# A change to a kernel

A Trainium2 kernel in raw Bass. Each change is traced through the code before it is run; then its result is given, and at the end why.

## The kernel

This version passes the check below. Parts that the changes do not touch are left out, as marked.

~~~python
from contextlib import ExitStack
import concourse.bass as bass
from concourse import mybir
F32 = mybir.dt.float32
I32 = mybir.dt.int32
BF16 = mybir.dt.bfloat16
U32 = mybir.dt.uint32
F32R = mybir.dt.float32r
ALU = mybir.AluOpType
ACT = mybir.ActivationFunctionType
AX = mybir.AxisListType
P = 128
BIG = 1.0e30
EPS = 1e-5
SLOPE = 0.2
def build(nc, x, src, dst, gW, att_src, att_dst, g_bias, gW_res, ln1_g, ln1_b, ln2_g, ln2_b,
          f_w1, f_b1, f_w2, f_b2, Wr, br, ln_g, ln_b, W1, b1, W2, b2, out):
    N, D = x.shape
    HEADS, HD = att_src.shape
# ... lines 20 to 22 left out
    MC = HID // P
    NT = -(-N // P)
    NB = -(-NT // 4)
    EB = 256
    NEB = dst.shape[0] // EB
    WIN = NT + 1
    GS = 8
    NG = -(-(NEB + NT - 1) // GS)
    NSTEP = NG * GS
    NK = -(-NSTEP // P)
    GT = 2 * GS
    HC = HD + 1
    AGG = HEADS * HC
    ROW = AGG + HEADS
    WROW = ROW + HEADS
# ... lines 38 to 40 left out
    CAP = -(-N // SLOT) * SLOT + SLOT
    XROW = D + 1 + E
    NGB = 4
    ctx = ExitStack()
    with ctx:
        pe, dve, act, pool, sp = nc.tensor, nc.vector, nc.scalar, nc.gpsimd, nc.sync
        def sem(name):
            return ctx.enter_context(nc.semaphore(name))
        def dram(name, shape, dt=F32):
            return nc.dram_tensor(name, shape, dt, kind="Internal").ap()
# ... lines 51 to 59 left out
        def rows_of(b):
            return slice(4 * b * P, (4 * b + tiles_of(b)) * P)
        node_table = dram("node_table", [NT * P, ROW])
# ... lines 63 to 68 stand in the diff
        WSZ = KC * HID
        PIECE = 512
        NPIECE = 2 * WSZ // PIECE
        split_w = dram("split_w", [E, 2, 2, P, WSZ])
        bank = [ctx.enter_context(nc.psum_tensor(f"bank{i}", [P, 512], F32)) for i in range(8)]
        def keep(name, shape, dt=F32):
# ... lines 75 to 82 stand in the diff
                     for i in range(2)]
        filled = keep("filled", [P, E])
        wr_sb = keep("wr_sb", [P, KC, E])
# ... lines 86 to 92 left out
        win_mem = keep("win_mem", [P, WIN * WROW])
        win = cut(win_mem, 0, WIN, WROW)
# ... lines 95 to 111 stand in the diff
        o += 2 * KC * 512
        res_st = [part(o + i * 4 * D, 4, D) for i in range(2)]
# ... lines 114 to 118 left out
        att = part(o, 2, D)
        att_tmp = part(o + 2 * D, D)
        bias_b = part(o + 3 * D, D)
# ... lines 122 to 130 stand in the diff
        first_w = part(PB0 + 400, NEB)
        iota_b = part(PB0 + 800, 400).bitcast(I32)
        le = part(PB0 + 1200, NEB)
        rows_i = part(PB0 + 1600, NK, EB).bitcast(I32)
# ... lines 135 to 166 stand in the diff
            return middle.enter_context(nc.sbuf_tensor(name, shape, dt))
# ... lines 168 to 201 left out
        def sb3(name, shape, dt=F32):
            return late.enter_context(nc.sbuf_tensor(name, shape, dt))
# ... lines 204 to 230 left out
        pool_const, dve_const, dve_step, act_step, pool_step = (
            sem(n) for n in ("pool_const", "dve_const", "dve_step", "act_step", "pool_step"))
        x_loaded = [sem(f"x_loaded{i}") for i in range(3)]
        win_set = sem("win_set")
# ... lines 235 to 237 left out
        h_made, h_kept, r_made, res_added = sem("h_made"), sem("h_kept"), sem("r_made"), sem("res_added")
# ... lines 239 to 242 left out
        rows_gathered, new_ready, last_ready = sem("rows_gathered"), sem("new_ready"), sem("last_ready")
        steps_stored = sem("steps_stored")
# ... lines 245 to 261 stand in the diff
            for k in range(KC):
# ... lines 263 to 298 left out
        def step(ins):
            ins.then_inc(dve_step, 1)
            dve_steps[0] += 1
            return dve_steps[0]
# ... lines 303 to 312 left out
        def normalize(j, to, xt, which):
            _, mv, rstd = norm_bufs[which]
            return dve.tensor_scalar(to, xt, mv[:, j, 0:1], rstd[:, j:j + 1], ALU.subtract, ALU.mult)
        def inverse_root(n, which):
            _, mv, rstd = norm_bufs[which]
            return pool.tensor_tensor(rstd[:, 0:n], mv[:, 0:n, 1], neg_half[:, 0:n], ALU.pow)
# ... lines 319 to 327 stand in the diff
                    t = step(dve.tensor_tensor(att_tmp, Wc[:, k, 0:D], att[:, s, :], ALU.mult))
# ... lines 329 to 379 left out
        def nodes_pool():
            pool.memset(ident[:, :], 0.0).then_inc(pool_const, 1)
            pool.memset(ones[:, :], 1.0).then_inc(pool_const, 1)
            pool.memset(neg_half[:, :], -0.5).then_inc(pool_const, 1)
            pool.wait_ge(pool_const, 1)
            pool.affine_select(out=ident[:, :], in_=ident[:, :], compare_op=ALU.not_equal,
# ... lines 386 to 391 stand in the diff
                    for s in range(2):
# ... lines 393 to 395 left out
        def nodes_pe():
            for i in range(NB + 2):
# ... lines 398 to 417 left out
                        ins.then_inc(r_made, 1)
# ... lines 419 to 425 stand in the diff
                        if i - 1 in COLS:
                            pe.wait_ge(cols_copied, 2 * NK * (COLS.index(i - 1) + 1) - 1 + k)
# ... lines 428 to 431 left out
        def nodes_act():
            for i in range(NB + 2):
# ... lines 434 to 443 left out
                if 1 <= i <= NB:
# ... lines 445 to 449 left out
                    for k in range(KC):
                        act.wait_ge(x_turned, KC * b + k + 1)
                        act.activation(xnT[b % 2][:, k, 0:n * P], bank[k][:, 0:n * P], ACT.Identity,
                                       scale=g1[:, 0, k:k + 1], bias=g1[:, 1, k:k + 1]).then_inc(xnT_ready, 1)
# ... lines 454 to 456 left out
        def prep_sp(i):
# ... lines 458 to 460 left out
            if i == 2:
                with nc.allow_non_contiguous_dma(reason="one element per step"):
                    sp.wait_ge(steps_located, 2)
# ... lines 464 to 470 stand in the diff
                sp.wait_ge(last_ready, 1)
                sp.dma_start(step_last.rearrange("(c p) e -> p c e", p=P), rows_n).then_inc(steps_stored, 16)
        def prep_pool(i):
# ... lines 474 to 476 left out
            if i == 4:
                pool.wait_ge(steps_located, 1)
                for c in range(NK):
                    at = bass.IndirectOffsetOnAxis(ap=tk_i[:, c:c + 1], axis=0)
                    pool.indirect_dma_start(rows_i[:, c, :], None, dst_rows, at).then_inc(rows_gathered, 16)
                    pool.indirect_dma_start(rows_s[:, c, :].bitcast(I32), None, src_rows, at).then_inc(rows_gathered, 16)
# ... lines 483 to 489 stand in the diff
                    pe.wait_ge(last_ready, 1)
                else:
                    pe.wait_ge(src_as_float, 1)
                for q in range(NK * 2):
# ... lines 494 to 498 left out
                    else:
                        pe.wait_ge(cols_copied, 2 * NK * COLS.index(i) + q - 1)
                    source = {6: src_f[:, c, j * P:(j + 1) * P], 7: rows_d[:, c, 1 + j * P:1 + (j + 1) * P],
                              9: rows_n[:, c, j * P:(j + 1) * P]}[i]
                    pe.transpose(bank[bk][:, 0:P], source, ident[:, :]).then_inc(cols_turned, 1)
# ... lines 504 to 510 stand in the diff
                dve.wait_ge(dve_step, t)
# ... lines 512 to 537 left out
            if i == 3:
                wr = win_row[:, :].rearrange("o (g k) -> o g k", k=GS)
                dve.wait_ge(prep_loaded, 32)
# ... lines 541 to 546 stand in the diff
                    t = step(dve.tensor_tensor(win_word[:, :], win_word[:, :], win_delta[:, :, k], ALU.bitwise_or))
                    dve.wait_ge(dve_step, t)
            if i == 5:
# ... lines 550 to 552 left out
                for c in range(NK):
# ... lines 554 to 559 stand in the diff
                dve.tensor_scalar(rows_n, rows_n, -BIG, None, ALU.mult).then_inc(new_ready, 1)
            if i in COLS:
                target = {6: src_col, 7: dst_col, 9: last_col}[i]
                for q in range(NK * 2):
                    c, j, bk = q // 2, q % 2, q % 2
# ... lines 565 to 583 stand in the diff
            return range(N_PIECES * g // (NG - 2), N_PIECES * (g + 1) // (NG - 2)) if 0 <= g < NG - 2 else range(0)
# ... lines 585 to 587 left out
        def load_piece(i):
            e, which, q = piece_at(i)
            columns = (HID, D)[which]
            whole, part = (1, columns // PIECE) if columns >= PIECE else (PIECE // columns, 1)
            at, width = q // part * whole, min(columns, PIECE)
            if i >= 2:
                sp.wait_ge(piece_low, i - 1)
            sp.dma_start(piece_full[i % 2][:, :].rearrange("p (k c) -> p k c", k=whole),
                         W_pieces[which][e][:, at:at + whole, q % part * width:(q % part + 1) * width]).then_inc(piece_loaded[i % 2], 16)
# ... lines 597 to 620 stand in the diff
            pool.wait_ge(residual_written[0], 16 * ((NB + 1) // 2))
            pool.wait_ge(residual_written[1], 16 * (NB // 2))
            pool.wait_ge(h_kept, NT)
# ... lines 624 to 631 left out
        def edges_sp():
# ... lines 633 to 635 left out
            with nc.allow_non_contiguous_dma(reason="small vectors, one element per partition"):
# ... lines 637 to 639 left out
                for e in range(E):
# ... lines 641 to 647 stand in the diff
                for i in pieces_of(g - 1):
                    store_piece(i)
                    if i + 2 < N_PIECES:
# ... lines 651 to 866 stand in the diff
                        dve.wait_ge(cand_turned, n)
# ... lines 868 to 897 stand in the diff
        x1_written = [sem(f"x1_written{i}") for i in range(2)]
# ... lines 899 to 925 left out
        def low(eng, lo, full, hi):
            return eng.tensor_tensor(lo, full, hi.bitcast(F32), ALU.subtract)
# ... lines 928 to 1162 left out
            def v(ins):
                dve.wait_ge(dve_step, step(ins))
# ... lines 1165 to 1342 left out
        def experts_sp():
# ... lines 1344 to 1347 left out
            sp.dma_start(sums[NT * P:, :].rearrange("(p i) c -> p i c", i=2), filling[:, :, 0:D]).then_inc(filled_sp, 16)
            sp.dma_start(expert_rows[E * CAP:, :].rearrange("(p i) c -> p i c", i=2), filling).then_inc(filled_sp, 16)
# ... lines 1350 to 1356 stand in the diff
                row[j] = sp.value_load(slot_i[0:1, 1, j:j + 1], min_val=0, max_val=E * CAP)
# ... lines 1358 to 1397 left out
            def v(ins):
                dve.wait_ge(dve_step, step(ins))
# ... lines 1400 to 1610 left out
~~~

## The check

Each version is built for the chip and then run in the instruction-level simulator with its race detector on. The run must end, and the outputs must be finite and agree with the reference within bounds. A version can fail by a data race, a semaphore race, a deadlock, NaN or inf, wrong values, a read of memory that it has not written, or a refusal by the build. The simulator fills memory that was never written with NaN and refuses most reads of bytes that still belong to an earlier tile.

## Change 1, to the kernel above

~~~diff
--- before.py
+++ after.py
@@ -63,6 +63,8 @@
         residual = dram("residual", [NT * P, D])
         step_new = dram("step_new", [NK * P, EB])
         step_last = dram("step_last", [NK * P, EB])
+        step_dst = dram("step_dst", [NK * P, EB], BF16)
+        step_same = dram("step_same", [NG, HEADS, GS])
         sums = dram("sums", [NT * P + SLOT, D])
         expert_rows = dram("expert_rows", [E * CAP + SLOT, XROW])
         step_win = dram("step_win", [NK * P, 1], I32)
@@ -75,8 +77,6 @@
             return ctx.enter_context(nc.sbuf_tensor(name, shape, dt))
         ident = keep("ident", [P, P])
         iota_row = keep("iota_row", [P, P])
-        iota16 = keep("iota16", [P, P], BF16)
-        ident16 = keep("ident16", [P, P], BF16)
         ones = keep("ones", [P, P])
         neg_half = keep("neg_half", [P, 8])
         norm_bufs = [[keep(f"{name}{i}", shape) for name, shape in (("stats", [P, 4, 6]), ("mv", [P, 4, 2]), ("rstd", [P, 4]))]
@@ -95,17 +95,18 @@
         early = ExitStack()
         def sb1(name, shape, dt=F32):
             return early.enter_context(nc.sbuf_tensor(name, shape, dt))
+        NOH = 3
         OH0 = NGB * GT * ROW
-        OT0 = OH0 + 2 * GT * P
-        edge_mem = sb1("edge_mem", [P, OT0 + 2 * GT * P])
+        OT0 = OH0 + NOH * GT * P
+        DR0 = OT0 + 2 * GT * P
+        END = DR0 + GT * P
+        edge_mem = sb1("edge_mem", [P, END])
         def part(offset, *shape):
             return cut(edge_mem, offset, *shape)
-        def half_part(offset):
-            return part(offset, GT * P // 2).bitcast(BF16).rearrange("p (t n) -> p t n", n=P)
         gath = [part(i * GT * ROW, GT, ROW) for i in range(NGB)]
-        onehot = [part(OH0 + i * GT * P, GT, P) for i in range(2)]
-        onehot16 = [half_part(OT0 + i * GT * P // 2) for i in range(2)]
-        onehot_t = [half_part(OT0 + (2 + i) * GT * P // 2) for i in range(2)]
+        onehot = [part(OH0 + i * GT * P, GT, P) for i in range(NOH)]
+        onehot_t = [part(OT0 + i * GT * P, GT * P) for i in range(2)]
+        dst_row = [part(DR0 + i * GT * P // 2, GT * P // 2).bitcast(BF16) for i in range(2)]
         xs = [part(i * 4 * D, 4, D) for i in range(3)]
         o = 12 * D
         xnT = [part(o + i * KC * 512, KC, 512) for i in range(2)]
@@ -122,9 +123,9 @@
         src_col = sb1("src_col", [P, NK * P, 2], I32)
         dst_col = sb1("dst_col", [P, NK * P, 2])
         last_col = sb1("last_col", [P, NK * P, 2])
-        win_row = sb1("win_row", [1, NSTEP], I32)
-        win_delta = sb1("win_delta", [1, NG, GS], I32)
         win_word = sb1("win_word", [1, NG], I32)
+        node_id = sb1("node_id", [P, 1])
+        node_id_i = sb1("node_id_i", [P, 1], I32)
         g1 = sb1("g1", [P, 2, KC])
         PB0 = OH0
         first = part(PB0, NEB).bitcast(I32)
@@ -135,32 +136,34 @@
         rows_s = part(PB0 + 1600 + NK * EB, NK, EB)
         rows_d = part(PB0 + 1600 + 2 * NK * EB, NK, EB + 2)
         rows_n = part(PB0 + 1600 + 3 * NK * EB + 16, NK, EB)
-        assert PB0 + 1600 + 4 * NK * EB + 16 <= OT0 + 2 * GT * P
+        rows_16 = part(PB0 + 1600 + 4 * NK * EB + 16, NK * EB // 2).bitcast(BF16).rearrange("p (c e) -> p c e", e=EB)
+        o = PB0 + 1600 + 4 * NK * EB + 16 + NK * EB // 2
+        win_row, win_delta = part(o, NSTEP)[0:1, :].bitcast(I32), part(o + NSTEP, NG, GS)[0:1, :, :].bitcast(I32)
+        same_row = part(o + 2 * NSTEP, NG, GS)[0:1, :, :]
+        assert o + 3 * NSTEP <= END - P
         src_f = rows_i[:, :, :].bitcast(F32)
         count = sb1("count", [P, 4 * 5])
         kf, tf, wf = count[:, 0:NK], count[:, NK:2 * NK], count[:, 2 * NK:3 * NK]
         kcol = sb1("kcol", [P, NK], I32)
         tk_i = sb1("tk_i", [P, NK], I32)
         wk_i = sb1("wk_i", [P, NK], I32)
-        iota_i = part(OT0 + 2 * GT * P - P, P).bitcast(I32)
+        iota_i = part(END - P, P).bitcast(I32)
         seg_new = [sb1(f"seg_new{i}", [HEADS * GS, EB]) for i in range(2)]
         seg_last = [sb1(f"seg_last{i}", [HEADS * GS, EB]) for i in range(2)]
         seg_max = sb1("seg_max", [HEADS * GS, EB])
         asrc = sb1("asrc", [P, 2, GS, HEADS])
-        cand = sb1("cand", [P, 3, 2, GS, HEADS + 1], BF16)
-        cand_rest = sb1("cand_rest", [P, 2, GS, HEADS])
-        old = sb1("old", [P, GS, 2 * HEADS])
-        newm = sb1("newm", [P, GS, HEADS])
-        nodeval = sb1("nodeval", [P, GS, 2 * HEADS])
-        parts = sb1("parts", [P, 3, GS, 2 * HEADS], BF16)
-        rest = sb1("rest", [P, GS, 2 * HEADS])
-        shift0 = sb1("shift0", [P, GS, HEADS])
+        cand = sb1("cand", [P, 2, GS, HEADS + 1])
+        same = [sb1(f"same{i}", [P, HEADS * GS]) for i in range(2)]
         absent = sb1("absent", [P, GS])
-        scale = [sb1(f"scale{i}", [P, GS, HEADS]) for i in range(2)]
+        newm, topped, before, shift0 = (sb1(n, [P, HEADS * GS]) for n in ("newm", "topped", "before", "shift0"))
+        run = sb1("run", [P, 2, HEADS * GS + 1])
+        summit = sb1("summit", [P, 2, HEADS * GS])
+        nodeval = [sb1(f"nodeval{i}", [P, 2, HEADS, GS]) for i in range(2)]
+        scale = [sb1(f"scale{i}", [P, HEADS, GS]) for i in range(2)]
         score = sb1("score", [P, GT, HEADS])
         wgt = sb1("wgt", [P, GT, HEADS])
         piece_full = [sb1(f"piece_full{i}", [P, PIECE]) for i in range(2)]
-        piece_hi, piece_lo = ([sb1(f"piece_{n}{i}", [P, PIECE], F32R) for i in range(2)] for n in ("hi", "lo"))
+        piece_hi, piece_lo = (sb1(f"piece_{n}", [P, PIECE], F32R) for n in ("hi", "lo"))
         early.close()
         middle = ExitStack()
         def sb2(name, shape, dt=F32):
@@ -245,17 +248,19 @@
         cols_turned, cols_copied, src_as_float = sem("cols_turned"), sem("cols_copied"), sem("src_as_float")
         gathered = [sem(f"gathered{i}") for i in range(NGB)]
         seg_loaded = [sem(f"seg_loaded{i}") for i in range(2)]
-        oh_ready, oh_turned, oht_ready, oh_wide = sem("oh_ready"), sem("oh_turned"), sem("oht_ready"), sem("oh_wide")
-        asrc_ready, asrc_turned = sem("asrc_ready"), sem("asrc_turned")
-        scanned, masked = sem("scanned"), sem("masked")
-        cand_turned, cand_high, cand_left, cand_middle, cand_split = (
-            sem(n) for n in ("cand_turned", "cand_high", "cand_left", "cand_middle", "cand_split"))
-        maxima_made, maxima_read = sem("maxima_made"), sem("maxima_read")
-        scale_taken, scale_ready, parts_ready = sem("scale_taken"), sem("scale_ready"), sem("parts_ready")
+        rows_spread = [sem(f"rows_spread{i}") for i in range(2)]
+        oh_ready, oht_ready, asrc_ready, asrc_turned = (
+            sem(n) for n in ("oh_ready", "oht_ready", "asrc_ready", "asrc_turned"))
+        scanned, masked, cand_turned, cand_ready = (sem(n) for n in ("scanned", "masked", "cand_turned", "cand_ready"))
+        maxima_made, maxima_read, maxima_kept, nodes_taken = (
+            sem(n) for n in ("maxima_made", "maxima_read", "maxima_kept", "nodes_taken"))
+        running_ready, nodeval_ready, scale_taken, scale_ready = (
+            sem(n) for n in ("running_ready", "nodeval_ready", "scale_taken", "scale_ready"))
         edge_vals, scored, weights_ready, weighted = sem("edge_vals"), sem("scored"), sem("weights_ready"), sem("weighted")
         summed, added = sem("summed"), sem("added")
-        edge_setup = sem("edge_setup")
-        piece_loaded, piece_stored = ([sem(f"{n}{i}") for i in range(2)] for n in ("piece_loaded", "piece_stored"))
+        edge_setup, same_ready, same_stored, dst_ready = (
+            sem(n) for n in ("edge_setup", "same_ready", "same_stored", "dst_ready"))
+        piece_loaded, piece_stored = [sem(f"piece_loaded{i}") for i in range(2)], sem("piece_stored")
         piece_high, piece_low = sem("piece_high"), sem("piece_low")
         n_const = 2 * KC + 5
         def nodes_sp():
@@ -319,9 +324,8 @@
         def nodes_dve():
             dve.wait_ge(pool_const, 5)
             dve.tensor_copy(iota_row[:, :], iota_i).then_inc(dve_const, 1)
-            dve.tensor_copy(iota16[:, :], iota_i).then_inc(dve_const, 1)
-            dve.wait_ge(pool_const, 7)
-            dve.tensor_copy(ident16[:, :], ident[:, :]).then_inc(dve_const, 1)
+            dve.wait_ge(pool_const, 8)
+            dve.tensor_copy(node_id[:, :], node_id_i[:, :]).then_inc(dve_const, 1)
             dve.wait_ge(const_loaded, 16 * n_const)
             for k in range(KC):
                 for s in range(2):
@@ -386,6 +390,7 @@
                                fill=1.0, base=0, pattern=[[-1, P]], channel_multiplier=1).then_inc(pool_const, 1)
             pool.iota(iota_i, pattern=[[1, P]], base=0, channel_multiplier=0).then_inc(pool_const, 1)
             pool.iota(fill_id[:, :], pattern=[[1, 2]], base=NT * P, channel_multiplier=2).then_inc(pool_const, 1)
+            pool.iota(node_id_i[:, :], pattern=[[0, 1]], base=0, channel_multiplier=1).then_inc(pool_const, 1)
             pool.iota(slot_number[:, :], pattern=[[1, NS]], base=0, channel_multiplier=0).then_inc(pool_const, 1)
             for i in range(NB + 2):
                 if 1 <= i <= NB:
@@ -419,7 +424,7 @@
                 if 1 <= i <= NB:
                     b = i - 1
                     pe.wait_ge(normed, b + 1)
-                    pe.wait_ge(pool_const, 7)
+                    pe.wait_ge(pool_const, 8)
                     for k in range(KC):
                         if b >= 1:
                             pe.wait_ge(xnT_ready, KC * (b - 1) + k + 1)
@@ -464,7 +469,14 @@
                     sp.dma_start(step_win.rearrange("(c p) o -> p (c o)", p=P), wk_i[:, :]).then_inc(win_stored, 16)
                     sp.wait_ge(win_stored, 16)
                     sp.dma_start(win_row[:, :], step_win[0:NSTEP, :].rearrange("k o -> o k")).then_inc(prep_loaded, 16)
+            if i == 3:
+                with nc.allow_non_contiguous_dma(reason="runs of eight flags, once for each head"):
+                    sp.wait_ge(same_ready, 1)
+                    for h in range(HEADS):
+                        sp.dma_start(step_same[:, h, :].unsqueeze(0), same_row).then_inc(same_stored, 16)
             if i == 5:
+                sp.wait_ge(dst_ready, 1)
+                sp.dma_start(step_dst.rearrange("(c p) e -> p c e", p=P), rows_16).then_inc(steps_stored, 16)
                 sp.wait_ge(new_ready, 1)
                 sp.dma_start(step_new.rearrange("(c p) e -> p c e", p=P), rows_n).then_inc(steps_stored, 16)
             if i == 8:
@@ -483,7 +495,7 @@
         def prep_pe(i):
             if i == 0:
                 pe.wait_ge(firsts_ready, 1)
-                pe.wait_ge(pool_const, 7)
+                pe.wait_ge(pool_const, 8)
                 pe.matmul(bank[7][:, 0:NEB], ones[0:1, :], first_w[0:1, :], start=True, stop=True).then_inc(firsts_spread, 1)
             if i in COLS:
                 if i == 9:
@@ -504,7 +516,7 @@
         def prep_dve(i):
             if i == 0:
                 dve.wait_ge(prep_loaded, 16)
-                dve.wait_ge(pool_const, 9)
+                dve.wait_ge(pool_const, 10)
                 t = step(dve.tensor_single_scalar(first[0:1, :], first[0:1, :], 7, ALU.arith_shift_right))
                 dve.wait_ge(dve_step, t)
                 t = step(dve.tensor_scalar(first_w[0:1, :], first[0:1, :], float(NT - 1), None, ALU.min))
@@ -541,6 +553,11 @@
                 t = step(dve.tensor_tensor(win_delta[:, :, 1:GS], wr[:, :, 1:GS], wr[:, :, 0:1].to_broadcast([1, NG, GS - 1]), ALU.subtract))
                 t = step(dve.tensor_copy(win_word[:, :], wr[:, :, 0]))
                 dve.wait_ge(dve_step, t)
+                t = step(dve.tensor_tensor(same_row[:, :, 1:GS], wr[:, :, 1:GS], wr[:, :, 0:GS - 1], ALU.not_equal))
+                dve.wait_ge(dve_step, t)
+                t = step(dve.memset(same_row[:, :, 0:1], 1.0))
+                dve.wait_ge(dve_step, t)
+                dve.tensor_scalar(same_row[:, :, :], same_row[:, :, :], -BIG, None, ALU.mult).then_inc(same_ready, 1)
                 for k in range(1, GS):
                     t = step(dve.tensor_single_scalar(win_delta[:, :, k], win_delta[:, :, k], 3 + 3 * k, ALU.logical_shift_left))
                     dve.wait_ge(dve_step, t)
@@ -554,6 +571,7 @@
                     t = step(dve.tensor_scalar(rows_d[:, c, 1:EB + 1], rows_i[:, c, :], kf[:, c:c + 1], None, ALU.subtract))
                 dve.wait_ge(dve_step, t)
                 dve.tensor_copy(src_f, rows_s.bitcast(I32)).then_inc(src_as_float, 1)
+                dve.tensor_copy(rows_16, rows_d[:, :, 1:EB + 1]).then_inc(dst_ready, 1)
                 for c in range(NK):
                     t = step(dve.tensor_tensor(rows_n[:, c, :], rows_d[:, c, 1:EB + 1], rows_d[:, c, 0:EB], ALU.not_equal))
                 dve.wait_ge(dve_step, t)
@@ -565,19 +583,15 @@
                     dve.wait_ge(cols_turned, 2 * NK * COLS.index(i) + q + 1)
                     dve.tensor_copy(target[:, c * P:(c + 1) * P, j], bank[bk][:, 0:P]).then_inc(cols_copied, 1)
             if i == 8:
-                dve.wait_ge(steps_stored, 16)
+                dve.wait_ge(steps_stored, 32)
                 for c in range(NK):
                     ins = dve.tensor_tensor(rows_n[:, c, :], rows_d[:, c, 1:EB + 1], rows_d[:, c, 2:EB + 2], ALU.not_equal)
                 ins.then_inc(last_ready, 1)
         b_asrc, b_cand, b_ms, b_edge = bank[0], bank[0], bank[1], bank[2]
+        SUM_BANK = (3, 4, 5, 6, 7)
         n_small = 1 + KC + 3 + 3 * E
         n_table = 16 * NB
         QUART = GT // 4
-        LATE = [(3 * QUART + k, 3 * QUART + k + 1) for k in range(QUART)]
-        PIECES_M = [(0, QUART), (QUART, 2 * QUART), (2 * QUART, 3 * QUART)] + LATE
-        NM = len(PIECES_M)
-        def piece_of(t):
-            return next(m for m, (a, z) in enumerate(PIECES_M) if a <= t < z)
         W_pieces = [w.rearrange("e (k p) c -> e p k c", p=P) for w in (W1, W2)]
         N_PIECES = E * NPIECE
         def pieces_of(g):
@@ -597,24 +611,27 @@
         def store_piece(i):
             e, which, q = piece_at(i)
             sp.wait_ge(piece_high, i + 1)
-            sp.dma_start(split_w[e, which, 0, :, q * PIECE:(q + 1) * PIECE], piece_hi[i % 2][:, :].bitcast(F32)).then_inc(piece_stored[i % 2], 16)
+            sp.dma_start(split_w[e, which, 0, :, q * PIECE:(q + 1) * PIECE], piece_hi[:, :].bitcast(F32)).then_inc(piece_stored, 16)
             sp.wait_ge(piece_low, i + 1)
-            sp.dma_start(split_w[e, which, 1, :, q * PIECE:(q + 1) * PIECE], piece_lo[i % 2][:, :].bitcast(F32)).then_inc(piece_stored[i % 2], 16)
-        def pieces_stored(eng, upto):
-            for i in range(2):
-                if (upto + 1 - i) // 2 > 0:
-                    eng.wait_ge(piece_stored[i], 32 * ((upto + 1 - i) // 2))
+            sp.dma_start(split_w[e, which, 1, :, q * PIECE:(q + 1) * PIECE], piece_lo[:, :].bitcast(F32)).then_inc(piece_stored, 16)
         def high_piece(i):
             act.wait_ge(piece_loaded[i % 2], 16 * (i // 2 + 1))
-            if i >= 2:
-                act.wait_ge(piece_stored[i % 2], 32 * (i // 2))
-                act.wait_ge(piece_low, i - 1)
-            act.copy(piece_hi[i % 2][:, :], piece_full[i % 2][:, :]).then_inc(piece_high, 1)
+            if i >= 1:
+                act.wait_ge(piece_stored, 32 * i)
+                act.wait_ge(piece_low, i)
+            act.copy(piece_hi[:, :], piece_full[i % 2][:, :]).then_inc(piece_high, 1)
         def low_piece(i):
             dve.wait_ge(piece_high, i + 1)
-            if i >= 2:
-                dve.wait_ge(piece_stored[i % 2], 32 * (i // 2))
-            low(dve, piece_lo[i % 2][:, :], piece_full[i % 2][:, :], piece_hi[i % 2][:, :]).then_inc(piece_low, 1)
+            if i >= 1:
+                dve.wait_ge(piece_stored, 32 * i)
+            low(dve, piece_lo[:, :], piece_full[i % 2][:, :], piece_hi[:, :]).then_inc(piece_low, 1)
+        def window(eng, words, g, k):
+            if g not in words:
+                words[g] = eng.value_load(win_word[0:1, g:g + 1], min_val=0, max_val=(1 << 27) - 1)
+            w = words[g] & 63
+            if k:
+                w = w + ((words[g] >> (3 + 3 * k)) & 7)
+            return nc.s_assert_within(w, 0, WIN - 1, skip_runtime_bounds_check_because="a step's window is at most WIN - 1")
         def edges_pool():
             pool.wait_ge(table_written, n_table)
             pool.wait_ge(cols_copied, 2 * NK * 3)
@@ -641,7 +658,8 @@
                     sp.dma_start(epar[:, e, 0:KC], ln_g[e, :].rearrange("(k p) -> p k", p=P)).then_inc(small_loaded, 16)
                     sp.dma_start(epar[:, e, KC:2 * KC], ln_b[e, :].rearrange("(k p) -> p k", p=P)).then_inc(small_loaded, 16)
                     sp.dma_start(epar[:, e, 2 * KC:], b1[e, :].rearrange("(m p) -> p m", p=P)).then_inc(small_loaded, 16)
-            sp.wait_ge(steps_stored, 32)
+            sp.wait_ge(steps_stored, 48)
+            sp.wait_ge(same_stored, 16 * HEADS)
             load_piece(0)
             load_piece(1)
             for g in range(NG):
@@ -651,216 +669,190 @@
                         load_piece(i + 2)
                 if g >= 2:
                     sp.wait_ge(masked, g - 1)
+                    sp.wait_ge(nodeval_ready, g - 1)
+                    sp.wait_ge(oht_ready, g - 1)
                 r = slice(g * GS, (g + 1) * GS)
+                sp.dma_start(dst_row[g % 2], step_dst[r, :].rearrange("k e -> (k e)").unsqueeze(0).to_broadcast([P, GS * EB])).then_inc(rows_spread[g % 2], 16)
+                sp.dma_start(same[g % 2][:, :], step_same[g, :, :].rearrange("h k -> (h k)").unsqueeze(0).to_broadcast([P, HEADS * GS])).then_inc(rows_spread[g % 2], 16)
                 sp.dma_start(seg_new[g % 2][:, :], step_new[r, :].unsqueeze(1).to_broadcast([GS, HEADS, EB])).then_inc(seg_loaded[g % 2], 16)
                 sp.dma_start(seg_last[g % 2][:, :], step_last[r, :].unsqueeze(1).to_broadcast([GS, HEADS, EB])).then_inc(seg_loaded[g % 2], 16)
         def edges_act():
+            words, steps = {}, [0]
+            def step(ins):
+                ins.then_inc(act_step, 1)
+                steps[0] += 1
+                act.wait_ge(act_step, steps[0])
+            def one_hot(n):
+                if n >= NOH:
+                    act.wait_ge(summed, GS * (n - NOH) + GS)
+                for t in range(GT):
+                    k = n * GS + t // 2
+                    ins = act.activation(onehot[n % NOH][:, t, :], iota_row[:, :], ACT.Abs, scale=-1.0, bias=dst_col[:, k, t % 2:t % 2 + 1])
+                step(ins)
+                act.activation(onehot[n % NOH], onehot[n % NOH], ACT.Relu, scale=-1.0, bias=ones[:, 0:1]).then_inc(oh_ready, 1)
+            def one_hot_turned(n):
+                act.wait_ge(rows_spread[n % 2], 32 * (n // 2 + 1))
+                if n >= 2:
+                    act.wait_ge(edge_vals, n - 1)
+                step(act.activation(onehot_t[n % 2], dst_row[n % 2], ACT.Abs, scale=-1.0, bias=node_id[:, :]))
+                act.activation(onehot_t[n % 2], onehot_t[n % 2], ACT.Relu, scale=-1.0, bias=ones[:, 0:1]).then_inc(oht_ready, 1)
+            def keep_maxima(g):
+                act.wait_ge(running_ready, g + 1)
+                for k in range(GS):
+                    ins = act.copy(win[:, window(act, words, g, k), AGG:ROW], run[:, 0, 1:].rearrange("p (h k) -> p h k", k=GS)[:, :, k])
+                ins.then_inc(maxima_kept, 1)
+                act.wait_ge(maxima_kept, g + 1)
+            def take_nodes(n):
+                if n >= 2:
+                    act.wait_ge(edge_vals, n - 1)
+                    act.wait_ge(scale_taken, n - 1)
+                for k in range(GS):
+                    ins = act.copy(nodeval[n % 2][:, :, :, k], win[:, window(act, words, n, k), AGG:WROW].rearrange("p (s h) -> p s h", s=2))
+                ins.then_inc(nodes_taken, 1)
             act.wait_ge(cols_copied, 2 * NK * 3)
-            act.wait_ge(new_ready, 1)
-            act.wait_ge(steps_stored, 32)
+            act.wait_ge(h_kept, NT)
+            act.wait_ge(win_set, 3)
+            act.wait_ge(dve_const, 2)
+            act.wait_ge(steps_stored, 48)
             for g in range(-1, NG + 1):
                 n = g + 1
                 if n < NG:
-                    o16 = onehot16[n % 2]
-                    if n >= 2:
-                        act.wait_ge(maxima_made, n - 1)
-                        act.wait_ge(oh_wide, n - 1)
-                    for t in range(GT):
-                        k = n * GS + t // 2
-                        ins = act.activation(o16[:, t, :], iota16[:, :], ACT.Abs, scale=-1.0, bias=dst_col[:, k, t % 2:t % 2 + 1])
-                    ins.then_inc(act_step, 1)
-                    act.wait_ge(act_step, n + 1)
-                    act.activation(o16, o16, ACT.Relu, scale=-1.0, bias=ones[:, 0:1]).then_inc(oh_ready, 1)
-                    if n >= 2:
-                        act.wait_ge(edge_vals, n - 1)
-                    for q in range(2):
-                        act.wait_ge(oh_turned, 2 * n + q + 1)
-                        act.copy(onehot_t[n % 2][:, q * GT // 2:(q + 1) * GT // 2, :],
-                                 bank[3 + q][:, :].bitcast(BF16).rearrange("p (t n) -> p t n", n=P)).then_inc(oht_ready, 1)
-                    for i in pieces_of(n):
-                        high_piece(i)
                     gb = gath[n % NGB].rearrange("p (k j) c -> p k j c", j=2)
                     act.wait_ge(gathered[n % NGB], 16 * GT * (n // NGB + 1))
                     if n >= 1:
                         act.wait_ge(asrc_turned, n)
                     act.copy(asrc[:, :, :, :], gb[:, :, :, AGG:ROW].rearrange("p k j h -> p j k h")).then_inc(asrc_ready, 1)
+                    one_hot(n)
+                    if n >= 1:
+                        act.wait_ge(maxima_made, n)
+                    act.copy(cand[:, :, :, HEADS:HEADS + 1], last_col[:, n * GS:(n + 1) * GS, :].rearrange("p k j -> p j k").unsqueeze(3))
+                    act.wait_ge(cand_turned, n + 1)
+                    act.copy(cand[:, :, :, 0:HEADS], b_cand[:, EB:EB + P].rearrange("p (j k h) -> p j k h", j=2, k=GS)).then_inc(cand_ready, 1)
+                if 0 <= g < NG:
+                    act.wait_ge(scored, g + 1)
+                    if g >= 1:
+                        act.wait_ge(weighted, 4 * g)
+                    act.activation(wgt[:, :, :], score[:, :, :], ACT.Exp).then_inc(weights_ready, 1)
+                    keep_maxima(g)
+                if n < NG:
+                    take_nodes(n)
                 if 0 <= g < NG:
                     act.wait_ge(scale_taken, g + 1)
                     act.activation(scale[g % 2][:, :, :], scale[g % 2][:, :, :], ACT.Exp).then_inc(scale_ready, 1)
                 if n < NG:
-                    values = b_cand[:, EB:EB + P].rearrange("p (j k h) -> p j k h", j=2, k=GS)
-                    if n >= 1:
-                        act.wait_ge(maxima_made, n)
-                    act.copy(cand[:, 0, :, :, HEADS:HEADS + 1],
-                             last_col[:, n * GS:(n + 1) * GS, :].rearrange("p k j -> p j k").unsqueeze(3))
-                    act.wait_ge(cand_turned, n + 1)
-                    act.copy(cand[:, 0, :, :, 0:HEADS], values).then_inc(cand_high, 1)
-                if 0 <= g < NG:
-                    act.wait_ge(scored, g + 1)
-                    if g >= 1:
-                        act.wait_ge(weighted, NM * g)
-                    act.activation(wgt[:, :, :], score[:, :, :], ACT.Exp).then_inc(weights_ready, 1)
-                if n < NG:
-                    act.wait_ge(cand_left, n + 1)
-                    act.copy(cand[:, 1, :, :, 0:HEADS], cand_rest[:, :, :, :]).then_inc(cand_middle, 1)
-                if 0 <= g < NG:
-                    act.wait_ge(oh_ready, g + 1)
-                    if g >= 2:
-                        act.wait_ge(summed, GS * (g - 2) + GS)
-                    act.copy(onehot[g % 2], onehot16[g % 2]).then_inc(oh_wide, 1)
+                    for i in pieces_of(n):
+                        high_piece(i)
+                    one_hot_turned(n)
         def edges_pe():
             pe.wait_ge(edge_setup, 1)
             pe.wait_ge(cols_copied, 2 * NK * 3)
             pe.wait_ge(res_added, NT)
             pe.wait_ge(h_kept, NT)
             pe.wait_ge(xnT_ready, KC * NB)
-            pe.wait_ge(dve_const, 3)
             for g in range(-1, NG + 1):
                 n = g + 1
-                if g >= 1:
-                    for k in range(GS):
-                        sum_step(g - 1, k)
                 if n < NG:
-                    o16 = onehot16[n % 2]
-                    pe.wait_ge(oh_ready, n + 1)
-                    for q in range(2):
-                        if n >= 1:
-                            pe.wait_ge(oht_ready, 2 * (n - 1) + q + 1)
-                        turned = bank[3 + q][:, :].bitcast(BF16)
-                        for j in range(GT // 2):
-                            ins = pe.transpose(turned[:, j * P:(j + 1) * P], o16[:, q * GT // 2 + j, :], ident16[:, :])
-                        ins.then_inc(oh_turned, 1)
                     pe.wait_ge(asrc_ready, n + 1)
                     if n >= 1:
-                        pe.wait_ge(cand_left, n)
+                        pe.wait_ge(scanned, n)
+                        pe.wait_ge(cand_ready, n)
                     for j in range(2):
                         ins = pe.transpose(b_asrc[0:HEADS * GS, j * P:(j + 1) * P], asrc[:, j, :, :].rearrange("p k h -> p (k h)"), ident[:, :])
                     ins.then_inc(asrc_turned, 1)
+                if g >= 1:
+                    for k in range(GS // 2):
+                        sum_step(g - 1, k)
                 if 0 <= g < NG:
-                    pe.wait_ge(parts_ready, g + 1)
-                    pe.wait_ge(oht_ready, 2 * g + 2)
+                    pe.wait_ge(nodeval_ready, g + 1)
+                    pe.wait_ge(oht_ready, g + 1)
                     if g >= 1:
                         pe.wait_ge(scored, g)
                     for t in range(GT):
-                        for i in range(3):
-                            ins = pe.matmul(b_edge[:, t * 16:(t + 1) * 16], onehot_t[g % 2][:, t, :], parts[:, i, t // 2, :],
-                                            start=(i == 0), stop=(i == 2))
+                        ins = pe.matmul(b_edge[:, t * 16:(t + 1) * 16], onehot_t[g % 2][:, t * P:(t + 1) * P],
+                                        nodeval[g % 2][:, :, :, t // 2], start=True, stop=True)
                     ins.then_inc(edge_vals, 1)
                 if n < NG:
                     pe.wait_ge(masked, n + 1)
                     for j in range(2):
                         ins = pe.transpose(b_cand[:, EB + j * 64:EB + (j + 1) * 64], seg_max[:, j * P:(j + 1) * P], ident[0:64, 0:64])
                     ins.then_inc(cand_turned, 1)
-                    pe.wait_ge(cand_split, n + 1)
+                if g >= 1:
+                    for k in range(GS // 2, GS):
+                        sum_step(g - 1, k)
+                if n < NG:
+                    pe.wait_ge(oh_ready, n + 1)
+                    pe.wait_ge(cand_ready, n + 1)
                     if n >= 1:
                         pe.wait_ge(maxima_read, n)
                     for k in range(GS):
                         for j in range(2):
-                            for i in range(3):
-                                ins = pe.matmul(b_ms[:, k * 9:(k + 1) * 9], o16[:, 2 * k + j, :], cand[:, i, j, k, :],
-                                                start=(i == j == 0), stop=(j == 1 and i == 2))
+                            ins = pe.matmul(b_ms[:, k * 9:(k + 1) * 9], onehot[n % NOH][:, 2 * k + j, :], cand[:, j, k, :],
+                                            start=(j == 0), stop=(j == 1))
                     ins.then_inc(maxima_made, 1)
         def sum_step(g, k):
             at = g * GS + k
-            pe.wait_ge(weighted, NM * g + piece_of(2 * k + 1) + 1)
-            pe.wait_ge(oh_wide, g + 1)
-            if at >= 3:
-                pe.wait_ge(added, at - 2)
+            pe.wait_ge(weighted, 4 * g + (2 * k + 1) // QUART + 1)
+            pe.wait_ge(oh_ready, g + 1)
+            if at >= len(SUM_BANK):
+                pe.wait_ge(added, at - len(SUM_BANK) + 1)
             for j in range(2):
-                ins = pe.matmul(bank[5 + at % 3][:, 0:AGG], onehot[g % 2][:, 2 * k + j, :], gath[g % NGB][:, 2 * k + j, 0:AGG],
-                                start=(j == 0), stop=(j == 1))
+                ins = pe.matmul(bank[SUM_BANK[at % len(SUM_BANK)]][:, 0:AGG], onehot[g % NOH][:, 2 * k + j, :],
+                                gath[g % NGB][:, 2 * k + j, 0:AGG], start=(j == 0), stop=(j == 1))
             ins.then_inc(summed, 1)
         def edges_dve():
             words = {}
-            def window(g, k):
-                if g not in words:
-                    words[g] = dve.value_load(win_word[0:1, g:g + 1], min_val=0, max_val=(1 << 27) - 1)
-                w = words[g] & 63
-                if k:
-                    w = w + ((words[g] >> (3 + 3 * k)) & 7)
-                return nc.s_assert_within(w, 0, WIN - 1, skip_runtime_bounds_check_because="a step's window is at most WIN - 1")
+            def v(ins):
+                dve.wait_ge(dve_step, step(ins))
             def node_chain(g):
-                ms = b_ms[:, 0:9 * GS].rearrange("p (k c) -> p k c", c=9)
-                window(g, 0)
+                ms = b_ms[:, 0:9 * GS].rearrange("p (k c) -> p c k", c=9)
+                nv = nodeval[g % 2]
+                nv_max, nv_dst = (nv[:, s, :, :].rearrange("p h k -> p (h k)") for s in range(2))
                 dve.wait_ge(maxima_made, g + 1)
-                t = step(dve.tensor_scalar(absent[:, :], ms[:, :, HEADS], BIG, -BIG, ALU.mult, ALU.add))
-                dve.wait_ge(dve_step, t)
-                dve.tensor_tensor(newm[:, :, :], ms[:, :, 0:HEADS], absent[:, :].unsqueeze(2).to_broadcast([P, GS, HEADS]), ALU.add).then_inc(maxima_read, 1)
+                v(dve.tensor_scalar(absent[:, :], ms[:, HEADS, :], BIG, -BIG, ALU.mult, ALU.add))
+                dve.tensor_tensor(newm[:, :].rearrange("p (h k) -> p h k", k=GS), ms[:, 0:HEADS, :],
+                                  absent[:, :].unsqueeze(1).to_broadcast([P, HEADS, GS]), ALU.add).then_inc(maxima_read, 1)
                 dve.wait_ge(maxima_read, g + 1)
-                for k in range(GS):
-                    w = window(g, k)
-                    if k:
-                        dve.wait_ge(dve_step, t)
-                    t = step(dve.tensor_copy(old[:, k, :], win[:, w, AGG:WROW]))
-                    yield
-                    dve.wait_ge(dve_step, t)
-                    t = step(dve.tensor_tensor(win[:, w, AGG:ROW], win[:, w, AGG:ROW], newm[:, k, :], ALU.max))
-                    yield
-                dve.wait_ge(dve_step, t)
+                dve.wait_ge(nodes_taken, g + 1)
+                v(dve.tensor_tensor(topped[:, :], newm[:, :], nv_max, ALU.max))
+                dve.wait_ge(rows_spread[g % 2], 32 * (g // 2 + 1))
                 if g >= 1:
-                    dve.wait_ge(edge_vals, g)
-                step(dve.tensor_tensor(newm[:, :, :], newm[:, :, :], old[:, :, 0:HEADS], ALU.max))
-                t = step(dve.tensor_copy(nodeval[:, :, 0:HEADS], old[:, :, HEADS:2 * HEADS]))
-                yield
-                dve.wait_ge(dve_step, t)
-                for m in (newm[:, :, :], old[:, :, 0:HEADS]):
-                    t = step(dve.tensor_tensor(m, m, nodeval[:, :, 0:HEADS], ALU.add))
-                yield
-                dve.wait_ge(dve_step, t)
-                step(dve.scalar_tensor_tensor(nodeval[:, :, HEADS:2 * HEADS], newm[:, :, :], SLOPE, newm[:, :, :], ALU.mult, ALU.max))
-                t = step(dve.scalar_tensor_tensor(shift0[:, :, :], old[:, :, 0:HEADS], SLOPE, old[:, :, 0:HEADS], ALU.mult, ALU.max))
-                yield
-                dve.wait_ge(dve_step, t)
-                t = step(dve.tensor_copy(parts[:, 0, :, :], nodeval[:, :, :]))
+                    dve.wait_ge(maxima_kept, g)
+                dve.tensor_tensor_scan(run[:, 0, 1:], same[g % 2][:, :], topped[:, :], -BIG, ALU.add, ALU.max).then_inc(running_ready, 1)
+                dve.wait_ge(running_ready, g + 1)
+                v(dve.tensor_tensor(before[:, :], run[:, 0, 0:HEADS * GS], same[g % 2][:, :], ALU.add))
+                v(dve.tensor_tensor(run[:, 1, 1:], before[:, :], nv_max, ALU.max))
+                v(dve.tensor_tensor(summit[:, :, :], run[:, :, 1:], nv_dst.unsqueeze(1).to_broadcast([P, 2, HEADS * GS]), ALU.add))
+                dve.scalar_tensor_tensor(nv_max, summit[:, 0, :], SLOPE, summit[:, 0, :], ALU.mult, ALU.max).then_inc(nodeval_ready, 1)
+                v(dve.scalar_tensor_tensor(shift0[:, :], summit[:, 1, :], SLOPE, summit[:, 1, :], ALU.mult, ALU.max))
+                dve.wait_ge(nodeval_ready, g + 1)
                 if g >= 2:
                     dve.wait_ge(added, GS * (g - 2) + GS)
-                dve.tensor_tensor(scale[g % 2][:, :, :], shift0[:, :, :], nodeval[:, :, HEADS:2 * HEADS], ALU.subtract).then_inc(scale_taken, 1)
-                yield
-                dve.wait_ge(dve_step, t)
-                t = step(dve.tensor_tensor(rest[:, :, :], nodeval[:, :, :], parts[:, 0, :, :], ALU.subtract))
-                yield
-                dve.wait_ge(dve_step, t)
-                t = step(dve.tensor_copy(parts[:, 1, :, :], rest[:, :, :]))
-                yield
-                dve.wait_ge(dve_step, t)
-                dve.tensor_tensor(parts[:, 2, :, :], rest[:, :, :], parts[:, 1, :, :], ALU.subtract).then_inc(parts_ready, 1)
+                dve.tensor_tensor(scale[g % 2][:, :, :].rearrange("p h k -> p (h k)"), shift0[:, :], nv_max, ALU.subtract).then_inc(scale_taken, 1)
+            def scale_and_add(p, k):
+                at = p * GS + k
+                acc = win[:, window(dve, words, p, k), 0:AGG]
+                acc_h = acc.rearrange("p (h c) -> p h c", c=HC)
+                dve.wait_ge(scale_ready, p + 1)
+                if at:
+                    dve.wait_ge(added, at)
+                v(dve.tensor_tensor(acc_h, acc_h, scale[p % 2][:, :, k].unsqueeze(2).to_broadcast([P, HEADS, HC]), ALU.mult))
+                dve.wait_ge(summed, at + 1)
+                dve.tensor_tensor(acc, acc, bank[SUM_BANK[at % len(SUM_BANK)]][:, 0:AGG], ALU.add).then_inc(added, 1)
             def messages(g, m):
-                first_, end = PIECES_M[m]
-                r = slice(first_, end)
+                r = slice(m * QUART, (m + 1) * QUART)
                 rows_ = gath[g % NGB][:, r, 0:AGG].rearrange("p t (h c) -> p t h c", c=HC)
                 dve.wait_ge(weights_ready, g + 1)
-                dve.tensor_tensor(rows_, rows_, wgt[:, r, :].unsqueeze(3).to_broadcast([P, end - first_, HEADS, HC]), ALU.mult).then_inc(weighted, 1)
-            dve.memset(cand[:, 1:3, :, :, HEADS:HEADS + 1], 0.0).then_inc(edge_setup, 1)
+                dve.tensor_tensor(rows_, rows_, wgt[:, r, :].unsqueeze(3).to_broadcast([P, QUART, HEADS, HC]), ALU.mult).then_inc(weighted, 1)
+            dve.memset(run[:, 0, 0:1], -BIG).then_inc(edge_setup, 1)
             dve.wait_ge(table_written, n_table)
-            dve.wait_ge(steps_stored, 32)
+            dve.wait_ge(steps_stored, 48)
+            dve.wait_ge(edge_setup, 1)
             dve.wait_ge(dve_step, dve_steps[0])
             for g in range(-1, NG + 1):
                 n = g + 1
-                if g >= 0:
-                    small = node_chain(g) if g < NG else iter(())
-                    next(small, None)
-                    for k in range(GS if g >= 1 else 0):
-                        p, at = g - 1, (g - 1) * GS + k
-                        if k < QUART:
-                            messages(p, 3 + k)
-                            next(small, None)
-                        w = window(p, k)
-                        acc = win[:, w, 0:AGG]
-                        acc_h = acc.rearrange("p (h c) -> p h c", c=HC)
-                        dve.wait_ge(scale_ready, p + 1)
-                        if at:
-                            dve.wait_ge(added, at)
-                        t_scaled = step(dve.tensor_tensor(acc_h, acc_h, scale[p % 2][:, k, :].unsqueeze(2).to_broadcast([P, HEADS, HC]), ALU.mult))
-                        next(small, None)
-                        dve.wait_ge(dve_step, t_scaled)
-                        dve.wait_ge(summed, at + 1)
-                        dve.tensor_tensor(acc, acc, bank[5 + at % 3][:, 0:AGG], ALU.add).then_inc(added, 1)
-                        next(small, None)
-                    for _ in small:
-                        pass
+                if 0 <= g < NG:
+                    node_chain(g)
                 if n < NG:
-                    for i in pieces_of(n):
-                        low_piece(i)
                     dve.wait_ge(asrc_turned, n + 1)
                     dve.wait_ge(seg_loaded[n % 2], 32 * (n // 2 + 1))
                     if n >= 1:
@@ -868,30 +860,28 @@
                     dve.tensor_tensor_scan(seg_max[:, :], seg_new[n % 2][:, :], b_asrc[0:HEADS * GS, 0:EB], -BIG, ALU.add, ALU.max).then_inc(scanned, 1)
                     dve.wait_ge(scanned, n + 1)
                     dve.tensor_tensor(seg_max[:, :], seg_max[:, :], seg_last[n % 2][:, :], ALU.mult).then_inc(masked, 1)
+                if g >= 1:
+                    for k in range(GS // 2):
+                        scale_and_add(g - 1, k)
+                if n < NG:
+                    for i in pieces_of(n - 1):
+                        low_piece(i)
                 if 0 <= g < NG:
-                    gb = gath[g % NGB]
                     ev = b_edge[:, 0:16 * GT].rearrange("p (t c) -> p t c", c=16)
                     dve.wait_ge(edge_vals, g + 1)
                     dve.wait_ge(gathered[g % NGB], 16 * GT * (g // NGB + 1))
                     if g >= 1:
                         dve.wait_ge(weights_ready, g)
-                    t = step(dve.tensor_tensor(score[:, :, :], gb[:, :, AGG:ROW], ev[:, :, 0:HEADS], ALU.add))
-                    dve.wait_ge(dve_step, t)
-                    t = step(dve.scalar_tensor_tensor(score[:, :, :], score[:, :, :], SLOPE, score[:, :, :], ALU.mult, ALU.max))
-                    dve.wait_ge(dve_step, t)
-                    dve.tensor_tensor(score[:, :, :], score[:, :, :], ev[:, :, HEADS:16], ALU.subtract).then_inc(scored, 1)
-                if n < NG:
-                    values = b_cand[:, EB:EB + P].rearrange("p (j k h) -> p j k h", j=2, k=GS)
-                    dve.wait_ge(cand_high, n + 1)
-                    dve.tensor_tensor(cand_rest[:, :, :, :], values, cand[:, 0, :, :, 0:HEADS], ALU.subtract).then_inc(cand_left, 1)
+                    v(dve.tensor_tensor(score[:, :, :], gath[g % NGB][:, :, AGG:ROW], ev[:, :, HEADS:16], ALU.add))
+                    v(dve.scalar_tensor_tensor(score[:, :, :], score[:, :, :], SLOPE, score[:, :, :], ALU.mult, ALU.max))
+                    v(dve.tensor_tensor(score[:, :, :], score[:, :, :], ev[:, :, 0:HEADS], ALU.subtract))
+                    dve.tensor_scalar(score[:, :, :], score[:, :, :], 0.0, None, ALU.min).then_inc(scored, 1)
+                if g >= 1:
+                    for k in range(GS // 2, GS):
+                        scale_and_add(g - 1, k)
                 if 0 <= g < NG:
-                    messages(g, 0)
-                if n < NG:
-                    dve.wait_ge(cand_middle, n + 1)
-                    dve.tensor_tensor(cand[:, 2, :, :, 0:HEADS], cand_rest[:, :, :, :], cand[:, 1, :, :, 0:HEADS], ALU.subtract).then_inc(cand_split, 1)
-                if 0 <= g < NG:
-                    messages(g, 1)
-                    messages(g, 2)
+                    for m in range(4):
+                        messages(g, m)
         layer_weights, layer_vectors = sem("layer_weights"), sem("layer_vectors")
         fw_high, fw_low, layer_pool, layer_dve = sem("fw_high"), sem("fw_low"), sem("layer_pool"), sem("layer_dve")
         layer_in = [sem(f"layer_in{i}") for i in range(2)]
@@ -1350,7 +1340,7 @@
             for e in range(1, E, 2):
                 at = sp.value_load(fill_at[0:1, e:e + 1], min_val=0, max_val=E * CAP)
                 sp.dma_start(expert_rows[bass.ds(at, SLOT), :].rearrange("(p i) c -> p i c", i=2), filling).then_inc(filled_sp, 16)
-            pieces_stored(sp, N_PIECES)
+            sp.wait_ge(piece_stored, 32 * N_PIECES)
             expert, row, changed = {}, {}, {}
             def pick(j):
                 expert[j] = sp.value_load(slot_i[0:1, 0, j:j + 1], min_val=0, max_val=E - 1)
~~~

### Trace

1. Hunks in order.
   - DRAM: adds `step_dst` (BF16) and `step_same`.
   - Keeps: removes `iota16` and `ident16`.
   - `edge_mem`: three fp32 `onehot` buffers, two fp32 `onehot_t`, and `dst_row` at `DR0`. Prep scratch gains `rows_16`, `win_row`, `win_delta` and `same_row`.
   - Small tiles: fp32 `cand`, `same`, `run`, `summit`, paired `nodeval`; `piece_hi` and `piece_lo` become single.
   - Semaphores: new set, with one `piece_stored`.
   - Constants: `node_id_i` iota, with pool counts 8 and 10.
   - Prep: SP stores `step_same` and `step_dst`; DVE makes `same_row` and `rows_16`; `steps_stored` becomes 32 in `prep_dve` and 48 later.
   - Piece helpers: `high_piece`, `low_piece` and `store_piece` use one buffer each.
   - `window` is shared. `edges_sp`, `edges_act`, `edges_pe` and `edges_dve` are reordered.
   - `experts_sp` waits on `32 * N_PIECES`.

2. Space. `edge_mem` goes from 4 to 6 blocks of `GT * P` = 2048 floats, so +16 KiB per partition. Savings are about 4 KiB from the pieces, 512 bytes from the two bf16 constants, and a few KiB from `win_row`, `win_delta`, `old`, `rest` and `parts`. The shapes that would form the total are left out, so the sum cannot be closed and stays a small open risk for H.

3. Do the constants have writers? `pool.iota(node_id_i...)` makes the eighth `pool_const`, and DVE waits for 8 before copying to `node_id`. `slot_number` moves to nine, with left-out lines supplying the rest; `prep_dve` moves from 9 to 10 consistently. ACT waits `dve_const` 2: the `iota_row` and `node_id` copies. Counts agree.

4. Is scratch overwritten while `same_row` is still being stored? SP waits `same_stored` at `16 * HEADS` before any spread DMA. ACT does not wait on it. With NK = 1, `same_row` starts beyond PB0 + 2768, past `onehot[0]` (2048 floats). `onehot[1]` is first written at n = 1, after `one_hot_turned(0)` waited `rows_spread[0]` at 32, which SP issues after the `same_stored` wait. Ordered. `rows_n` and `rows_16` are covered by `steps_stored` 48: three stores of 16.

5. PSUM bank 0. PE turns `asrc` for n = 1 only after `scanned` 1 and `cand_ready` 1, so neither the DVE scan nor the ACT copy is still reading. The `cand` transposes follow `masked`, which follows the scan. In bank 1, PE waits `maxima_read`; in bank 2, `scored`. The five sum banks wait `added, at - 4`: at = 5 waits 1, so bank 3 has been read. These close.

6. Window memory: ACT writes columns `AGG:ROW` in `keep_maxima` and reads `AGG:WROW` after its own `maxima_kept` wait. DVE touches only `0:AGG`. Disjoint. `run` is rewritten by DVE only after `maxima_kept, g`. Repeated windows within one `keep_maxima` are written in k order by one strict-FIFO engine. `take_nodes(n)` waits `edge_vals` and `scale_taken` at n - 1, covering the previous users of `nodeval[n % 2]`.

7. Single `piece_stored`. `high_piece(i)` waits `32 * i`. Stores of piece i itself require `piece_high` i + 1, so only pieces 0..i-1 can have contributed, and 32 * i is their full sum. No semaphore ambiguity.

8. Now the order of pieces against the rest of each queue. SP in iteration g runs:
   `for i in pieces_of(g - 1): store_piece(i)`,
   and only then the `rows_spread` and `seg_loaded[g % 2]` DMAs. `store_piece` contains `sp.wait_ge(piece_low, i + 1)`. So the segment rows of group n are not issued until every piece of `pieces_of(n - 1)` has its low half.
   DVE in the iteration with n = g + 1 runs: `dve.wait_ge(seg_loaded[n % 2], 32 * (n // 2 + 1))`, the scan, the mask, the first half of `scale_and_add`, and after these `for i in pieces_of(n - 1): low_piece(i)`.
   Does the low half of `pieces_of(n - 1)` precede the wait for group n's rows anywhere? The removed loop ran `low_piece` for `pieces_of(n)` before the wait, one group ahead. The new one is after it and one group later.

9. First trips, supposing `pieces_of(0)` is {0}.
   - SP g = 0: `pieces_of(-1)` is empty; it issues group 0's rows, so `seg_loaded[0]` reaches 32.
   - DVE g = -1, n = 0: the wait for 32 is met, scan 0 and mask 0 run, and `pieces_of(-1)` is empty.
   - ACT g = -1: `high_piece(0)` gives `piece_high` 1.
   - SP g = 1: the high store of piece 0 goes out, then SP stops at `piece_low >= 1`.
   - DVE g = 0, n = 1: `node_chain(0)` finishes on group 0's data. DVE then waits `seg_loaded[1] >= 32`, whose only increments are SP's two DMAs later in g = 1.
   - `low_piece(0)` sits behind that wait. `piece_low` stays 0 and `seg_loaded[1]` stays 0.
   Each queue waits on an instruction behind the other's wait.

10. Could `pieces_of(0)` be empty and save it? The ranges `N_PIECES * g // (NG - 2)` tile all pieces over g = 0..NG-3. Some g = m therefore holds the first piece. At n = m + 1 ≤ NG - 2 the scan is still executed, and the same two waits meet: SP iteration m + 1 needs `piece_low` 1, and DVE needs group m + 1's rows first. With at least one piece, no value of E or NG avoids this. No left-out line lies between `for g in range(NG):` and the store loop, and the `edges_dve` loop is printed in full.

11. Middle and last trips are similar. For the middle pair n - 1, n the same order repeats. At n = NG - 1, `pieces_of(NG - 2)` is empty, so the end alone would be free. A second cycle is possible if a group holds two pieces: ACT `high_piece(i + 1)` waits `piece_low` before ACT makes the next `asrc`, which DVE's scan needs. That depends on left-out sizes and is met no earlier.

12. Operand legality, briefly. The scan reads `same` and `topped` in SBUF, both starting at partition 0. `b_edge` matmuls have 16 columns each, 256 in all, inside one bank. The final `min` with 0 on `score` reads SBUF. The DVE adds take at most one PSUM operand. None is refused by the stated rules.

13. Weighing: the SP–DVE cycle is certain on every schedule and comes at the first group after one with a piece. No earlier race or unwritten read was found. The unclosed SBUF total is the only rival. The forecast is that the run will not end, with SP held on `piece_low` and DVE held on `seg_loaded`.

Verdict before the run: it deadlocks (chance of passing: 4 in 100).

### Result

The version deadlocked.

~~~text
DeadlockException: Deadlock detected!
simulate(): machine quiescent with 19 timeline(s) still parked — deadlock:
  core 0 I-208: parked on SemWait { wait: SyncWait { sync_type: semaphore, id: 175, ant_name: Some("piece_low"), wait_mode: sem_ge_imm, wait_value: Some(1), wait_reg: None }, receive_overhead_ns: 0 }
  core 0 I-22828: parked on SemWait { wait: SyncWait { sync_type: semaphore, id: 142, ant_name: Some("seg_loaded1"), wait_mode: sem_ge_imm, wait_value: Some(32), wait_reg: None }, receive_overhead_ns: 11 }
  core 0 I-39419: parked on SemWait { wait: SyncWait { sync_type: semaphore, id: 150, ant_name: Some("masked"), wait_mode: sem_ge_imm, wait_value: Some(2), wait_reg: None }, receive_overhead_ns: 29 }
  core 0 I-5807: parked on SemWait { wait: SyncWait { sync_type: semaphore, id: 165, ant_name: Some("summed"), wait_mode: sem_ge_imm, wait_value: Some(8), wait_reg: None }, receive_overhead_ns: 8 }
  core 0 I-9756: parked on SemWait { wait: SyncWait { sync_type: semaphore, id: 151, ant_name: Some("cand_turned"), wait_mode: sem_ge_imm, wait_value: Some(2), wait_reg: None }, receive_overhead_ns: 8 }
[cut]
~~~

## Trying a fix

Steps 8 and 9 found it: I-208 is SP's `store_piece(0)` at `piece_low` 1, and I-22828 is DVE before scan 1 at `seg_loaded1` 32. `low_piece` must precede the scan's waits; putting it before `asrc_turned` also cures step 11's two-piece cycle.

~~~diff
--- before.py
+++ after.py
@@ -853,4 +853,6 @@
                 if 0 <= g < NG:
                     node_chain(g)
+                    for i in pieces_of(g):
+                        low_piece(i)
                 if n < NG:
                     dve.wait_ge(asrc_turned, n + 1)
@@ -864,7 +866,4 @@
                     for k in range(GS // 2):
                         scale_and_add(g - 1, k)
-                if n < NG:
-                    for i in pieces_of(n - 1):
-                        low_piece(i)
                 if 0 <= g < NG:
                     ev = b_edge[:, 0:16 * GT].rearrange("p (t c) -> p t c", c=16)
~~~

`node_chain(g)` needs only rows of group g and ACT work placed before `high_piece`, so `low_piece` can run; SP then stores and issues the next rows. Several pieces in a group alternate ACT, DVE and SP without a cycle. No count or space changes. Later groups never ran: left-out code may depend on `act_step`, now raised twice a group, or reuse the piece buffers early. Passing is likelier than not. Chance of passing: 72 in 100.

The patched version failed with a data race.

~~~text
RaceCondition: Single-core race (core 0)
WRITE(win_mem) without proper synchronization with prior op WRITE(win_mem) which is Activation instruction #177, but this WRITE is only synchronized with Activation instructions through #172.
Prior Instruction I-9760 : ACT TensorCopy wait:S[running_ready]>=1 out=[dt.float32@win_mem_set:R[Activation_tmp_9619][[14000, 128], [1, 8]]] in=[dt.float32@run_set+1:[[130, 128], [8, 8]]] 
Current Instruction I-9761 : ACT TensorCopy out=[dt.float32@win_mem_set:R[Activation_tmp_9634][[14000, 128], [1, 8]]] in=[dt.float32@run_set+2:[[130, 128], [8, 8]]] 
Prior Instruction Traceback:
  File 
~~~

### A second try, on top of the first

The first try's cause was right and the deadlock is gone; a second fault that it hid shows. I-9760 and I-9761 are the copies for two successive k in `keep_maxima`: their inputs are `run_set+1` and `run_set+2`, their outputs eight columns of `win_mem` at a register address. Neighbouring steps may share a window, so both can write `win[:, window(act, words, g, k), AGG:ROW]`. Only the last copy raises `maxima_kept`, and the first waits on `running_ready`; nothing waits between them. Step 6 let queue order stand for completion. The later maximum must land last, so each copy needs a completion wait before the next. Counting `maxima_kept` for every copy supplies it; DVE's wait must then become `GS * g`. The message is cut after its traceback starts.

~~~diff
--- before.py
+++ after.py
@@ -700,7 +700,6 @@
                 act.wait_ge(running_ready, g + 1)
                 for k in range(GS):
-                    ins = act.copy(win[:, window(act, words, g, k), AGG:ROW], run[:, 0, 1:].rearrange("p (h k) -> p h k", k=GS)[:, :, k])
-                ins.then_inc(maxima_kept, 1)
-                act.wait_ge(maxima_kept, g + 1)
+                    act.copy(win[:, window(act, words, g, k), AGG:ROW], run[:, 0, 1:].rearrange("p (h k) -> p h k", k=GS)[:, :, k]).then_inc(maxima_kept, 1)
+                    act.wait_ge(maxima_kept, GS * g + k + 1)
             def take_nodes(n):
                 if n >= 2:
@@ -817,5 +816,5 @@
                 dve.wait_ge(rows_spread[g % 2], 32 * (g // 2 + 1))
                 if g >= 1:
-                    dve.wait_ge(maxima_kept, g)
+                    dve.wait_ge(maxima_kept, GS * g)
                 dve.tensor_tensor_scan(run[:, 0, 1:], same[g % 2][:, :], topped[:, :], -BIG, ALU.add, ALU.max).then_inc(running_ready, 1)
                 dve.wait_ge(running_ready, g + 1)
~~~

Each of the eight copies now completes before the next issues, so writes to a shared window are ordered. The last wait is `GS * (g + 1)`, so `take_nodes` still reads finished maxima, and DVE's `GS * g` covers all copies of group g - 1 before `run` is rewritten. Increments of group g follow `running_ready`, hence DVE's wait. The other printed ACT rewrites have waits. Later groups and left-out phases, reusing early memory, remain untested. Chance of passing: 73 in 100.

The patched version passed the check.

The run confirms both cures together, and that left-out phases accept the new order; neither hunk of the second patch was tested alone, and the patched version was not run on a chip. The patch gives up overlap between window copies, and low halves running behind the scan. "needs only rows of group g and ACT work" is false: `node_chain` also waits for PE's `maxima_made` and, from g = 2, DVE's `added`.

## Why change 1 failed

Each queue meets its waits in the written order, and here the increment that each queue waited for lay behind the other queue's wait. The first kernel ran `low_piece` for `pieces_of(n)` before DVE's segment wait, so SP's `pieces_of(g - 1)` was safe. A chip would hang too, since the Trainium skill ("Debugging Trainium Hangs") names unsatisfiable semaphore waits as a cause.

For the second fault, the detector takes an earlier ACT write as done only through a completion wait or an explicit drain, also before the next ACT write. These runs do not show whether a chip would land the two writes out of order. The first kernel's DVE waited for `dve_step` between successive maximum updates.

The trace in hindsight. The forecast was right, by the true cause; steps 8 to 10 decided it.

Step 3 is false: "makes the eighth `pool_const`" and "`slot_number` moves to nine". The printed order gives three memsets, `affine_select`, `iota_i`, `fill_id`, then `node_id_i` seventh and `slot_number` eighth. The waits still agree.

Step 6 is wrong to rest repeated windows on "one strict-FIFO engine": the first try's run reported those copies as a race. So step 13's "The unclosed SBUF total is the only rival" is false as well; the build had settled that total.

Step 9 supposed one piece in `pieces_of(0)`. The `seg_loaded1` and `piece_low` values show that it was not empty. A wait for `cand_turned` 2, likely in ACT and past `high_piece` of group 0, points to exactly one.

Step 11's two-piece cycle was not seen. Its "met no earlier" is false: with two pieces in group 0, ACT would stop in `high_piece(1)` at n = 0, and DVE would stop at `dve.wait_ge(asrc_turned, n + 1)`, which stands before its `seg_loaded` wait.

To carry over. When work inside a software-pipelined loop moves past a wait or to a later group, list for each queue which group's increment precedes which wait, and check that a producer of loads does not first wait for work its consumer does only after those loads. Where ScalarE or VectorE may write the same bytes twice in a row, look for a completion wait between the writes; queue order is not one. TensorE's accumulating matmuls into one bank, as in `sum_step`, passed the check in queue order alone.
